# A change to a kernel

A Trainium2 kernel in raw Bass. Each change is traced through the code before it is run; then its result is given, and at the end why.

## The inputs

From the reference program:

~~~python
kernel_name = 'mk_flamingo_gated_d1_seqx_r8_c6b47f'
~~~

The reference program's inputs, by name, type and shape:

~~~text
x: float32 [4, 256, 256]
ctx_1024: float32 [4, 256, 128]
g_xattn: float32 [1]
g_ffn: float32 [1]
L0_xattn_in_proj_w: float32 [256, 128]
L0_xattn_conv_w: float32 [256, 4]
L0_xattn_conv_b: float32 [256]
L0_xattn_x_proj_w: float32 [40, 256]
L0_xattn_dt_proj_w: float32 [256, 8]
L0_xattn_dt_proj_b: float32 [256]
L0_xattn_A_log: float32 [256, 16]
L0_xattn_D: float32 [256]
L0_ffn_w1: float32 [704, 256]
L0_ffn_w2: float32 [704, 256]
L0_ffn_w3: float32 [256, 704]
~~~

## The kernel

This version passes the check below. Parts that the changes do not touch are left out, as marked.

~~~python
from contextlib import ExitStack
import concourse.bass as bass
from concourse import mybir
F32 = mybir.dt.float32
BF16 = mybir.dt.bfloat16
ALU = mybir.AluOpType
ACT = mybir.ActivationFunctionType
AX_X = mybir.AxisListType.X
P = 128
NB = 4
L = 256
DM = 128
DI = 256
EH = DI // P
DS = 16
DR = 8
DC = 4
H = 704
HC = 6
HF = H // P
HL = H - HF * P
KD = L // P
NG = 4
NGRP = DS // NG
TPB = NGRP * EH
NT = NB * TPB
QW = 512
LN_EPS = 1e-5
Q_EPS = 1e-8
N_DECAY = 3
N_STATE = 3
N_PROD = 3
N_CREP = 2
N_WARM = 14
LAG = 2
HALVED = list(range(NT - 2))
C_CONVW, C_CONVB, C_DTB, C_ALOG, C_D = 0, DC, DC + 1, DC + 2, DC + 2 + DS
NPAR = C_D + 1
BC = 2 * DS
DT0 = 3 * BC
def schedule():
    before, middle, after = ([[] for _ in range(NT + 16)] for _ in range(3))
    for b, s in ((1, -2), (2, 2), (3, 5)):
        if b > 1:
            after[s] += [("in", b, 0)]
            before[s + 1] += [("tap", b, 0)]
            after[s + 1] += [("taps", b, 0)]
            before[s + 2] += [("conv_tanh", b, 0), ("silu_conv", b, 0)]
        after[s + 2] += [("rows", b, 0)]
        before[s + 3] += [("split_rows", b, 0), ("rest_rows", b, 0)]
        after[s + 3] += [("dt", b, 0)]
        before[s + 4] += [("abs_dt", b, 0), ("relu_dt", b, 0)]
    after[2] += [("softplus_log", 1, 0)]
    before[3] += [("softplus_sum", 1, 0), ("delta_u", 1, 0)]
    after[9] += [("softplus_log", 2, 0)]
    before[10] += [("softplus_sum", 2, 0), ("delta_u", 2, 0)]
    after[0] += [("stats", 0, 0)]
    after[1] += [("stats", 1, 0), ("rstd", 0, 0)]
    before[2] += [("ln_shift", 0, 0)]
    for i in range(3):
        after[i] += [("abs_w", i, 0)]
    after[3] += [("gamma", 0, 0)]
    before[4] += [("thresholds", 0, 0)]
    after[5] += [("quant", 0, 0)]
    after[7] += [("quant", 1, 0)]
    after[8] += [("quant", 2, 0)]
    for b, s in enumerate((4, 8, 13, 21)):
        after[s] += [("z_half", b, 0), ("z_tanh", b, 0)]
        before[s + 1] += [("gate", b, 0)]
    for b in range(NB):
        s = TPB * (b + 1) + 2
        before[s] += [("mix", b, 0)]
        after[s] += [("mix_t", b, 0), ("x1", b, 0), ("rstd2", b, 0)]
        middle[s + 1] += [("shift2", b, 0)]
        after[s + 1] += [("z2", b, 0), ("z2_t", b, 0), ("z2_hi", b, 0), ("z2_rest", b, 0)]
        before[s + 2] += [("z2_mid", b, 0), ("z2_lo", b, 0)]
        for h in range(HC):
            after[s + 2 + h] += [("up", b, h)]
        for h in range(HC):
            before[s + 3 + h] += [("up_tanh", b, h)]
            middle[s + 3 + h] += [("hidden", b, h)]
            after[s + 3 + h] += [("down", b, h)]
        middle[s + 4 + HC - 1] += [("out", b, 0)]
    return before, middle, after
def gated_ssm_ffn_kernel(nc, x, ctxT, gains, winT, par, xwT, dtwT, w1T, w2T, w3T, out):
    before, middle, after = schedule()
    with ExitStack() as es:
        def sb(name, shape, dt=F32):
            return es.enter_context(nc.sbuf_tensor(name, shape, dt))
        def psum(name, cols):
            return es.enter_context(nc.psum_tensor(name, [P, cols], F32))
        def sem(name):
            return es.enter_context(nc.semaphore(name))
        par_sb = sb("par_sb", [P, EH, NPAR])
        half_conv = sb("half_conv", [P, EH, DC + 1])
        a_neg = sb("a_neg", [P, EH, DS])
        a_exp = sb("a_exp", [P, EH, DS])
        gains_sb = sb("gains_sb", [P, 2])
        tanh_g = sb("tanh_g", [P, 2])
        half_tanh_g = sb("half_tanh_g", [P, 2])
        win_sb = sb("win_sb", [P, DI])
        ctx_sb = sb("ctx_sb", [P, NB, L])
# ... lines 103 to 117 left out
        row_of3 = sb("row_of3", [3 * BC, BC], BF16)
        pick = sb("pick", [3 * BC, BC, P], BF16)
        conv = sb("conv", [P, NB, EH, L])
        conv_t = sb("conv_t", [P, NB, EH, L])
        u_sb = sb("u_sb", [P, NB, EH, L])
        dt_low = sb("dt_low", [P, NB, L])
        bc_parts = sb("bc_parts", [3 * BC, NB, L], BF16)
        bc_rest = sb("bc_rest", [3 * BC, NB, L])
        bc_mid = sb("bc_mid", [3 * BC, NB, L], BF16)
        dt_x = sb("dt_x", [P, NB, EH, L])
        dt_abs = sb("dt_abs", [P, NB, EH, L])
        dt_ln = sb("dt_ln", [P, NB, EH, L])
        delta = sb("delta", [P, NB, EH, L])
        du = sb("du", [P, NB, EH, L])
# ... lines 132 to 139 left out
        ln_rstd = sb("ln_rstd", [P, NB * KD])
        ln_shift = sb("ln_shift", [P, NB * KD])
        minus_half = sb("minus_half", [P, NB * KD])
        z_half, z_tanh, gate = dt_x, conv_t, dt_ln
        y_d = sb("y_d", [P, EH, L])
        mixed = sb("mixed", [P, EH, L])
        x1_sb = sb("x1_sb", [P, 2, KD, L])
        st2 = sb("st2", [P, NB * KD, 6])
# ... lines 148 to 156 left out
        up_tanh = sb("up_tanh", [P, 2, L])
        hidden = sb("hidden", [P, 2, HC, L])
        ps_b = psum("ps_b", 2 * QW)
        ps_db = psum("ps_db", 2 * QW)
        ps_c = psum("ps_c", QW)
        ps_y = psum("ps_y", QW)
        ps_w0 = psum("ps_w0", QW)
        ps_w1 = psum("ps_w1", QW)
        ld_par, ld_win, ld_ctx0, ld_ctx, ld_xw, ld_dtw = (sem(n) for n in (
            "ld_par", "ld_win", "ld_ctx0", "ld_ctx", "ld_xw", "ld_dtw"))
        ld_g, ld_x, ld_w1, ld_w2, ld_w3, ld_w3l = (sem(n) for n in (
            "ld_g", "ld_x", "ld_w1", "ld_w2", "ld_w3", "ld_w3l"))
        ident_ready, rows_ready, const_ready = sem("ident_ready"), sem("rows_ready"), sem("const_ready")
        pool_init = sem("pool_init")
        pick_ready = sem("pick_ready")
        half_conv_ready, a_exp_ready, a_ready = sem("half_conv_ready"), sem("a_exp_ready"), sem("a_ready")
        zeros_ready, prod_half_done = sem("zeros_ready"), sem("prod_half_done")
        xw_ready, decay_zeroed = sem("xw_ready"), sem("decay_zeroed")
        tanh_g_ready, half_g_ready = sem("tanh_g_ready"), sem("half_g_ready")
        in_done, tap_done, conv_step = sem("in_done"), sem("tap_done"), sem("conv_step")
        conv_tanh_done, u_done = sem("conv_tanh_done"), sem("u_done")
        rows_done, dt_low_done, bc_hi_done = sem("rows_done"), sem("dt_low_done"), sem("bc_hi_done")
        bc_rest_done, bc_mid_done, bc_lo_done = sem("bc_rest_done"), sem("bc_mid_done"), sem("bc_lo_done")
        dt_done, dt_relu_done, dt_abs_done = sem("dt_done"), sem("dt_relu_done"), sem("dt_abs_done")
        dt_exp_done, dt_ln_done = sem("dt_exp_done"), sem("dt_ln_done")
        delta_done, du_done = sem("delta_done"), sem("du_done")
# ... lines 183 to 189 left out
        z_half_done, z_tanh_done, gate_done = sem("z_half_done"), sem("z_tanh_done"), sem("gate_done")
        y_d_done, mixed_done, mixed_t_done = sem("y_d_done"), sem("mixed_done"), sem("mixed_t_done")
# ... lines 192 to 197 left out
        def unit_end(b):
            return min(b, 2) + 1
        UNITS = (slice(0, 1), slice(1, 2), slice(2, NB))
        def in_bank(b):
            return (ps_w0, ps_y, ps_w0, ps_w1)[b]
        def up_bank(b, h):
            return ps_c if b == NB - 1 and h % 2 else ps_w0
        block = es.enter_context(nc.Block())
        @block.sync
        def _(sp):
            sp.dma_start(ctx_sb[:, 0, :], ctxT[:, 0, :]).then_inc(ld_ctx0, 16)
            sp.dma_start(win_sb[:], winT).then_inc(ld_win, 16)
            sp.dma_start(par_sb[:], par.rearrange("(h p) c -> p h c", p=P)).then_inc(ld_par, 16)
            sp.dma_start(ctx_sb[:, 1:NB, :], ctxT[:, 1:NB, :]).then_inc(ld_ctx, 16)
            sp.dma_start(xw_in[:], xwT.rearrange("(h p) c -> p h c", p=P)).then_inc(ld_xw, 16)
            sp.dma_start(dtw_sb[DT0:DT0 + DR, :], dtwT).then_inc(ld_dtw, 16)
            sp.dma_start(x_sb[:], x.rearrange("b (t p) d -> p b t d", p=P)).then_inc(ld_x, 16)
            sp.dma_start(gains_sb[:], gains.partition_broadcast(P)).then_inc(ld_g, 16)
            sp.dma_start(w_up_in[:, 0], w1T.rearrange("(k p) h -> p k h", p=P)).then_inc(ld_w1, 16)
            sp.dma_start(w_up_in[:, 1], w2T.rearrange("(k p) h -> p k h", p=P)).then_inc(ld_w2, 16)
            sp.dma_start(w_down_in[:, 0:HF, :],
                         w3T[0:HF * P, :].rearrange("(c p) d -> p c d", p=P)).then_inc(ld_w3, 16)
            sp.dma_start(w_down_in[0:HL, HF, :], w3T[HF * P:H, :]).then_inc(ld_w3l, 16)
            for b in range(NB):
                for t in range(KD):
                    sp.wait_ge(out_done, KD * b + t + 1)
                    sp.dma_start(out[b, t * P:(t + 1) * P, :], x_sb[:, b, t, :]).then_inc(stored, 16)
            sp.wait_ge(stored, 16 * NB * KD)
        @block.gpsimd
        def _(pool):
# ... lines 228 to 242 left out
            def delta_u(unit):
                bs = UNITS[unit]
                pool.wait_ge(delta_done, unit + 1)
                pool.wait_ge(u_done, EH * bs.stop)
                nc.gpsimd.tensor_tensor(du[:, bs], delta[:, bs], u_sb[:, bs], ALU.mult).then_inc(du_done, 1)
# ... lines 248 to 258 left out
            def own_steps(steps):
                for what, b, h in steps:
                    if what == "delta_u":
                        delta_u(b)
                    elif what == "rstd":
                        pool.wait_ge(ve_done, 1)
                        pool.wait_ge(const_ready, 2)
                        nc.gpsimd.tensor_tensor(ln_rstd[:], ln_ve[:], minus_half[:],
                                                ALU.pow).then_inc(rstd_done, 1)
                    elif what == "rstd2":
                        c = slice(KD * b, KD * b + KD)
                        pool.wait_ge(ve2_done, b + 1)
                        nc.gpsimd.tensor_tensor(rstd2[:, c], ve2[:, c], minus_half[:, c],
                                                ALU.pow).then_inc(rstd2_done, 1)
                    elif what == "z2_lo":
                        pool.wait_ge(mid_done, b + 1)
                        if b > 0:
                            pool.wait_ge(up_done, HC * b)
                        nc.gpsimd.tensor_tensor(z2_lo[:], z2_rest[:], z2_mid[:],
                                                ALU.subtract).then_inc(lo_done, 1)
# ... lines 279 to 282 left out
                own_steps(after[s])
        @block.scalar
        def _(act):
            def conv_tap(b):
                act.wait_ge(in_done, EH * (b + 1))
                if b == 0:
                    act.wait_ge(half_conv_ready, 1)
                for e in range(EH):
                    nc.scalar.activation(conv[:, b, e, :], in_bank(b)[:, e * L:(e + 1) * L], ACT.Identity,
                                         bias=half_conv[:, e, DC:DC + 1],
                                         scale=half_conv[:, e, DC - 1:DC]).then_inc(tap_done, 1)
            def conv_tanh(b):
                for e in range(EH):
                    act.wait_ge(conv_step, EH * (DC - 1) * (b + 1) - EH + e + 1)
                    nc.scalar.activation(conv_t[:, b, e, :], conv[:, b, e, :],
                                         ACT.Tanh).then_inc(conv_tanh_done, 1)
            def split_rows(b):
                act.wait_ge(rows_done, b + 1)
                nc.scalar.activation(dt_low[DT0:DT0 + DR, b, :], ps_w1[DT0:DT0 + DR, 0:L],
                                     ACT.Copy).then_inc(dt_low_done, 1)
                nc.scalar.activation(bc_parts[:, b, :], ps_w1[0:3 * BC, 0:L],
                                     ACT.Copy).then_inc(bc_hi_done, 1)
# ... lines 305 to 309 left out
            def relu_dt(b):
                for e in range(EH):
                    nc.scalar.activation(dt_x[:, b, e, :], ps_w0[:, e * L:(e + 1) * L], ACT.Relu,
                                         bias=par_sb[:, e, C_DTB:C_DTB + 1]).then_inc(dt_relu_done, 1)
# ... lines 314 to 337 left out
                                     ps_c[:].rearrange("p (n l) -> p n l", n=2), ACT.Copy).then_inc(c_rep_done, 1)
            def own_steps(steps):
                for what, b, h in steps:
                    if what == "tap":
                        conv_tap(b)
                    elif what == "conv_tanh":
                        conv_tanh(b)
                    elif what == "split_rows":
                        split_rows(b)
# ... lines 347 to 376 left out
                                                 scale=ln_half[:, c:c + 1]).then_inc(z_half_done, 1)
                    elif what == "z_tanh":
                        act.wait_ge(z_half_done, EH * (b + 1))
                        act.wait_ge(u_done, EH * (b + 1))
                        nc.scalar.activation(z_tanh[:, b], z_half[:, b], ACT.Tanh).then_inc(z_tanh_done, 1)
                    elif what == "z2":
                        act.wait_ge(shift2_done, b + 1)
                        if b > 0:
# ... lines 385 to 407 left out
            act.wait_ge(rows_ready, 1)
            nc.scalar.activation(pick[:, 0:DS], row_of3[:, 0:DS, None].to_broadcast([3 * BC, DS, P]),
                                 ACT.Copy).then_inc(pick_ready, 1)
            conv_tap(0)
            nc.scalar.activation(a_exp[:], par_sb[:, :, C_ALOG:C_ALOG + DS], ACT.Exp).then_inc(a_exp_ready, 1)
            conv_tap(1)
            conv_tanh(0)
            act.wait_ge(ld_g, 16)
            nc.scalar.activation(tanh_g[:], gains_sb[:], ACT.Tanh).then_inc(tanh_g_ready, 1)
# ... lines 417 to 434 left out
                own_steps(after[s])
        @block.vector
        def _(dve):
            def conv_taps(b):
                dve.wait_ge(tap_done, EH * (b + 1))
                done = EH * (DC - 1) * b
                for k in range(1, DC):
                    for e in range(EH):
                        if k > 1:
                            dve.wait_ge(conv_step, done - EH + 1)
                        nc.vector.scalar_tensor_tensor(
                            out=conv[:, b, e, k:L], in0=in_bank(b)[:, e * L:(e + 1) * L - k],
                            scalar=half_conv[:, e, DC - 1 - k:DC - k], in1=conv[:, b, e, k:L],
                            op0=ALU.mult, op1=ALU.add).then_inc(conv_step, 1)
                        done += 1
            def silu_conv(b):
                for e in range(EH):
                    dve.wait_ge(conv_tanh_done, EH * b + e + 1)
                    nc.vector.scalar_tensor_tensor(out=u_sb[:, b, e, :], in0=conv_t[:, b, e, :], scalar=1.0,
                                                   in1=conv[:, b, e, :], op0=ALU.add,
                                                   op1=ALU.mult).then_inc(u_done, 1)
            def rest_rows(b):
                dve.wait_ge(bc_hi_done, b + 1)
                nc.vector.tensor_tensor(bc_rest[:, b, :], ps_w1[0:3 * BC, 0:L], bc_parts[:, b, :],
                                        ALU.subtract).then_inc(bc_rest_done, 1)
                dve.wait_ge(bc_rest_done, b + 1)
                low = slice(2 * BC, 3 * BC)
                nc.vector.tensor_copy(bc_mid[low, b, :], bc_rest[low, b, :]).then_inc(bc_mid_done, 1)
                nc.vector.tensor_copy(bc_parts[BC:2 * BC, b, :],
                                      bc_rest[BC:2 * BC, b, :]).then_inc(bc_mid_done, 1)
                dve.wait_ge(bc_mid_done, 2 * b + 1)
                nc.vector.tensor_tensor(bc_parts[low, b, :], bc_rest[low, b, :], bc_mid[low, b, :],
                                        ALU.subtract).then_inc(bc_lo_done, 1)
            def softplus_sum(unit):
                bs = UNITS[unit]
                dve.wait_ge(dt_ln_done, unit + 1)
                dve.wait_ge(dt_relu_done, EH * bs.stop)
                nc.vector.tensor_tensor(delta[:, bs], dt_x[:, bs], dt_ln[:, bs], ALU.add).then_inc(delta_done, 1)
            def scan_tile(t, between):
                b, g, e = t // TPB, (t % TPB) // EH, t % EH
                grp = t // EH
# ... lines 476 to 495 left out
                        decay[t % N_DECAY][:].rearrange("p n l -> p (n l)")[:, q * QW:(q + 1) * QW],
                        ps_db[:, q * QW:(q + 1) * QW], 0.0, ALU.mult, ALU.add).then_inc(scan_done, 1)
            nc.vector.memset(zeros[:], 0.0).then_inc(zeros_ready, 1)
            dve.wait_ge(ld_par, 16)
            nc.vector.tensor_scalar(half_conv[:], par_sb[:, :, C_CONVW:C_CONVW + DC + 1], 0.5, None,
                                    ALU.mult).then_inc(half_conv_ready, 1)
            dve.wait_ge(ld_xw, 16)
            for k in range(3):
                nc.vector.tensor_copy(xw_sb[:, :, k * BC:(k + 1) * BC], xw_in[:, :, 0:BC]).then_inc(xw_ready, 1)
            nc.vector.tensor_copy(xw_sb[:, :, DT0:DT0 + DR], xw_in[:, :, BC:BC + DR]).then_inc(xw_ready, 1)
            for i in range(N_DECAY):
                nc.vector.memset(decay[i][:, :, 0:1], 0.0).then_inc(decay_zeroed, 1)
            def own_steps(steps):
                for what, b, h in steps:
                    if what == "taps":
                        conv_taps(b)
                    elif what == "silu_conv":
                        silu_conv(b)
                    elif what == "rest_rows":
                        rest_rows(b)
                    elif what == "softplus_sum":
                        softplus_sum(b)
                    elif what == "stats":
                        dve.wait_ge(ld_x, 16)
                        cs = range(b * NB * KD // 2, (b + 1) * NB * KD // 2)
# ... lines 521 to 562 left out
                    elif what == "quant":
# ... lines 564 to 569 left out
                        for rows, cs in ((P, slice(0, HF)), (HL, slice(HF, HC))):
                            nc.vector.scalar_tensor_tensor(
                                out=w_down_q[0:rows, cs], in0=w_down_in[0:rows, cs], scalar=thr[0:rows, 2:3],
                                in1=below[0:rows, cs], op0=ALU.is_gt, op1=ALU.subtract).then_inc(quant_done, 1)
                    elif what == "gate":
                        dve.wait_ge(z_tanh_done, b + 1)
                        nc.vector.scalar_tensor_tensor(out=gate[:, b], in0=z_tanh[:, b], scalar=1.0,
                                                       in1=z_half[:, b], op0=ALU.add,
                                                       op1=ALU.mult).then_inc(gate_done, 1)
                    elif what == "mix":
                        dve.wait_ge(sum_done, TPB * (b + 1))
                        for e in range(EH):
                            nc.vector.scalar_tensor_tensor(
                                out=y_d[:, e, :], in0=u_sb[:, b, e, :], scalar=par_sb[:, e, C_D:C_D + 1],
                                in1=ps_y[:, e * L:(e + 1) * L], op0=ALU.mult, op1=ALU.add).then_inc(y_d_done, 1)
                        dve.wait_ge(y_d_done, EH * (b + 1))
                        dve.wait_ge(gate_done, b + 1)
                        if b > 0:
                            dve.wait_ge(mixed_t_done, b)
                        nc.vector.scalar_tensor_tensor(
                            out=mixed[:], in0=y_d[:], scalar=tanh_g[:, 0:1], in1=gate[:, b],
                            op0=ALU.mult, op1=ALU.mult).then_inc(mixed_done, 1)
                    elif what == "x1":
                        dve.wait_ge(mixed_t_done, b + 1)
# ... lines 594 to 625 left out
                    elif what == "out":
                        dve.wait_ge(down_done, b + 1)
                        for t in range(KD):
                            nc.vector.scalar_tensor_tensor(
                                out=x_sb[:, b, t, :], in0=ps_w1[:, t * L:(t + 1) * L],
                                scalar=half_tanh_g[:, 1:2], in1=x1_sb[:, b % 2, t, :],
                                op0=ALU.mult, op1=ALU.add).then_inc(out_done, 1)
            dve.wait_ge(half_conv_ready, 1)
            conv_taps(0)
            dve.wait_ge(a_exp_ready, 1)
            nc.vector.tensor_scalar(a_neg[:], a_exp[:], -1.0, None, ALU.mult).then_inc(a_ready, 1)
            silu_conv(0)
            conv_taps(1)
            rest_rows(0)
            silu_conv(1)
            dve.wait_ge(dt_abs_done, EH)
            for e in range(EH):
                nc.vector.tensor_scalar(dt_x[:, 0, e, :], ps_w0[:, e * L:(e + 1) * L],
                                        par_sb[:, e, C_DTB:C_DTB + 1], 0.0, ALU.add,
                                        ALU.max).then_inc(dt_relu_done, 1)
            softplus_sum(0)
            dve.wait_ge(delta_done, 1)
            nc.vector.tensor_tensor(du[:, 0], delta[:, 0], u_sb[:, 0], ALU.mult).then_inc(du_done, 1)
            dve.wait_ge(tanh_g_ready, 1)
# ... lines 650 to 656 left out
                own_steps(after[s])
        @block.tensor
        def _(pe):
            def project_in(b):
                if b < 2:
                    pe.wait_ge(ld_ctx0 if b == 0 else ld_ctx, 16)
                elif b == 2:
                    pe.wait_ge(dt_relu_done, EH * b)
                else:
                    pe.wait_ge(bc_rest_done, b)
                for e in range(EH):
                    nc.tensor.matmul(in_bank(b)[:, e * L:(e + 1) * L], win_sb[:, e * P:(e + 1) * P],
                                     ctx_sb[:, b, :], start=True, stop=True).then_inc(in_done, 1)
            def rows_bc_dt(b):
                if b == 0:
                    pe.wait_ge(xw_ready, 4)
                else:
                    pe.wait_ge(bc_rest_done, b)
                    if b == 2:
                        pe.wait_ge(thr_step, 2)
                    if b == 3:
                        pe.wait_ge(conv_step, EH * (DC - 1) * (b + 1))
                for e in range(EH):
                    pe.wait_ge(u_done, EH * b + e + 1)
                    last = nc.tensor.matmul(ps_w1[0:DT0 + DR, 0:L], xw_sb[:, e, :], u_sb[:, b, e, :],
                                            start=(e == 0), stop=(e == EH - 1))
                last.then_inc(rows_done, 1)
            def project_dt(b):
                if b == 0:
                    pe.wait_ge(ld_dtw, 16)
                else:
                    pe.wait_ge(dt_relu_done, EH * b)
                pe.wait_ge(dt_low_done, b + 1)
                if b > 0:
                    pe.wait_ge(conv_step, EH * (DC - 1) * (b + 1))
                for e in range(EH):
                    last = nc.tensor.matmul(ps_w0[:, e * L:(e + 1) * L],
                                            dtw_sb[DT0:DT0 + DR, e * P:(e + 1) * P],
                                            dt_low[DT0:DT0 + DR, b, :], start=True, stop=True)
                last.then_inc(dt_done, 1)
            def spread_b(grp):
                b, g = grp // NGRP, grp % NGRP
                if g == 0:
                    pe.wait_ge(bc_mid_done, 2 * (b + 1))
                    pe.wait_ge(bc_lo_done, b + 1)
                if grp == 0:
                    pe.wait_ge(pick_ready, 1)
                else:
                    pe.wait_ge(db_done, 2 * EH * grp)
                for n in range(NG):
                    last = nc.tensor.matmul(ps_b[:, n * L:(n + 1) * L], pick[:, NG * g + n, :],
                                            bc_parts[:, b, :], start=True, stop=True)
                last.then_inc(b_rep_done, 1)
            def spread_c(grp, half):
                b, g = grp // NGRP, grp % NGRP
                if g == 0 and half == 0 and b > 0:
                    pe.wait_ge(bc_mid_done, 2 * (b + 1))
                    pe.wait_ge(bc_lo_done, b + 1)
                if grp == 0 and half == 0:
                    pe.wait_ge(pick_ready, 2)
                else:
                    pe.wait_ge(c_rep_done, 2 * grp + half)
                if b > 0 and (g, half) == (2, 0):
                    pe.wait_ge(x1_done, b)
                if b > 0 and (g, half) == (2, 1):
                    pe.wait_ge(rest_done, b)
                for n in range(2):
                    last = nc.tensor.matmul(ps_c[:, n * L:(n + 1) * L], pick[:, DS + NG * g + 2 * half + n, :],
                                            bc_parts[:, b, :], start=True, stop=True)
                last.then_inc(c_psum_done, 1)
            def sum_states(t):
                b, g, e = t // TPB, (t % TPB) // EH, t % EH
                if t in HALVED:
                    pe.wait_ge(prod_half_done, HALVED.index(t) + 1)
                else:
                    pe.wait_ge(prod_done, t + 1)
                left = NG // 2 if t in HALVED else NG
                if t % TPB == 0:
                    pe.wait_ge(conv_step, EH * (DC - 1) * 2) if b == 0 else pe.wait_ge(y_d_done, EH * b)
                for n in range(left):
                    last = nc.tensor.matmul(ps_y[:, e * L:(e + 1) * L], ident[:], prod[t % N_PROD][:, n, :],
                                            start=(t % TPB == 0 and n == 0),
                                            stop=(t % TPB == TPB - 1 and n == left - 1), skip_group_check=True)
                last.then_inc(sum_done, 1)
            def own_steps(steps):
                for what, b, h in steps:
                    if what == "in":
                        project_in(b)
                    elif what == "rows":
                        rows_bc_dt(b)
                    elif what == "dt":
# ... lines 748 to 813 left out
            pe.wait_ge(zeros_ready, 1)
            for i in range(N_WARM):
                nc.tensor.matmul(ps_w1[:], zeros[:, 0:P], zeros[:], start=True, stop=True)
            pe.wait_ge(ld_win, 16)
            project_in(0)
            project_in(1)
            rows_bc_dt(0)
            project_dt(0)
            spread_b(0)
            spread_c(0, 0)
            spread_c(0, 1)
            for s in range(len(after)):
                own_steps(before[s])
                if s % 2 == 0 and s < NT:
                    if s > 0:
                        spread_b(s // 2)
                        spread_c(s // 2, 1)
                if s == 0:
                    pe.wait_ge(ident_ready, 1)
                if LAG <= s < NT + LAG:
                    sum_states(s - LAG)
                if s % 2 == 1 and s + 1 < NT:
                    spread_c((s + 1) // 2, 0)
                own_steps(after[s])
def kernel(**inputs):
    import numpy as np
# ... lines 840 to 842 left out
    pre = "L0_xattn_"
    xw = a[pre + "x_proj_w"]
    arrays = {
        "x": a["x"],
        "ctxT": a["ctx_1024"].transpose(2, 0, 1),
        "gains": np.concatenate([a["g_xattn"], a["g_ffn"]]),
        "winT": a[pre + "in_proj_w"].T,
        "par": np.concatenate([a[pre + "conv_w"], a[pre + "conv_b"][:, None], a[pre + "dt_proj_b"][:, None],
                               a[pre + "A_log"], a[pre + "D"][:, None]], axis=1),
        "xwT": np.concatenate([xw[DR:], xw[:DR]], axis=0).T,
        "dtwT": a[pre + "dt_proj_w"].T,
        "w1T": a["L0_ffn_w1"].T,
# ... lines 855 to 859 left out
    for name, v in arrays.items():
        v = np.ascontiguousarray(v)
        ins[f"in_{name}"] = v
        args.append(nc.dram_tensor(f"in_{name}", v.shape, mybir.dt.from_np(v.dtype), kind="ExternalInput").ap())
    out = nc.dram_tensor("out_0", (NB, L, L), F32, kind="ExternalOutput").ap()
# ... lines 865 to 868 left out
~~~

## The check

Each version is built for the chip and then run in the instruction-level simulator with its race detector on. The run must end, and the outputs must be finite and agree with the reference within bounds. A version can fail by a data race, a semaphore race, a deadlock, NaN or inf, wrong values, a read of memory that it has not written, or a refusal by the build. The simulator fills memory that was never written with NaN and refuses most reads of bytes that still belong to an earlier tile.

## Change 1, to the kernel above

~~~diff
--- before.py
+++ after.py
@@ -28,61 +28,60 @@
 LN_EPS = 1e-5
 Q_EPS = 1e-8
 N_DECAY = 3
-N_STATE = 3
+N_STATE = 4
 N_PROD = 3
-N_CREP = 2
+N_CREP = 3
 N_WARM = 14
 LAG = 2
-HALVED = list(range(NT - 2))
-C_CONVW, C_CONVB, C_DTB, C_ALOG, C_D = 0, DC, DC + 1, DC + 2, DC + 2 + DS
+HALVED = [t for t in range(TPB, NT - 2) if t % 2 == 1]
+C_CONVB, C_DTB, C_ALOG, C_D = 0, 1, 2, 2 + DS
 NPAR = C_D + 1
 BC = 2 * DS
 DT0 = 3 * BC
 def schedule():
     before, middle, after = ([[] for _ in range(NT + 16)] for _ in range(3))
-    for b, s in ((1, -2), (2, 2), (3, 5)):
+    for b, s in ((1, -2), (2, 3), (3, 6)):
         if b > 1:
-            after[s] += [("in", b, 0)]
-            before[s + 1] += [("tap", b, 0)]
-            after[s + 1] += [("taps", b, 0)]
-            before[s + 2] += [("conv_tanh", b, 0), ("silu_conv", b, 0)]
+            after[s] += [("conv", b, 0)]
+            before[s + 1] += [("conv_tanh", b, 0)]
+            middle[s + 1] += [("silu_conv", b, 0)]
         after[s + 2] += [("rows", b, 0)]
-        before[s + 3] += [("split_rows", b, 0), ("rest_rows", b, 0)]
+        before[s + 3] += [("split_rows", b, 0)]
+        middle[s + 3] += [("rest_rows", b, 0)]
         after[s + 3] += [("dt", b, 0)]
         before[s + 4] += [("abs_dt", b, 0), ("relu_dt", b, 0)]
     after[2] += [("softplus_log", 1, 0)]
-    before[3] += [("softplus_sum", 1, 0), ("delta_u", 1, 0)]
-    after[9] += [("softplus_log", 2, 0)]
-    before[10] += [("softplus_sum", 2, 0), ("delta_u", 2, 0)]
+    after[3] += [("softplus_sum", 1, 0), ("delta_u", 1, 0)]
+    after[10] += [("softplus_log", 2, 0)]
+    after[11] += [("softplus_sum", 2, 0), ("delta_u", 2, 0)]
     after[0] += [("stats", 0, 0)]
     after[1] += [("stats", 1, 0), ("rstd", 0, 0)]
-    before[2] += [("ln_shift", 0, 0)]
+    after[2] += [("ln_shift", 0, 0)]
     for i in range(3):
         after[i] += [("abs_w", i, 0)]
     after[3] += [("gamma", 0, 0)]
-    before[4] += [("thresholds", 0, 0)]
+    after[4] += [("thresholds", 0, 0)]
     after[5] += [("quant", 0, 0)]
-    after[7] += [("quant", 1, 0)]
+    after[6] += [("quant", 1, 0)]
     after[8] += [("quant", 2, 0)]
     for b, s in enumerate((4, 8, 13, 21)):
         after[s] += [("z_half", b, 0), ("z_tanh", b, 0)]
-        before[s + 1] += [("gate", b, 0)]
+        after[s + 1] += [("gate", b, 0)]
     for b in range(NB):
-        s = TPB * (b + 1) + 2
+        s = TPB * (b + 1) + (2 if b < NB - 1 else 1)
         before[s] += [("mix", b, 0)]
         after[s] += [("mix_t", b, 0), ("x1", b, 0), ("rstd2", b, 0)]
         middle[s + 1] += [("shift2", b, 0)]
         after[s + 1] += [("z2", b, 0), ("z2_t", b, 0), ("z2_hi", b, 0), ("z2_rest", b, 0)]
         before[s + 2] += [("z2_mid", b, 0), ("z2_lo", b, 0)]
         for h in range(HC):
-            after[s + 2 + h] += [("up", b, h)]
-        for h in range(HC):
-            before[s + 3 + h] += [("up_tanh", b, h)]
-            middle[s + 3 + h] += [("hidden", b, h)]
-            after[s + 3 + h] += [("down", b, h)]
-        middle[s + 4 + HC - 1] += [("out", b, 0)]
+            middle[s + 3 + h] += [("up", b, h)]
+            before[s + 4 + h] += [("up_tanh", b, h)]
+            middle[s + 4 + h] += [("hidden", b, h)]
+            after[s + 4 + h] += [("down", b, h)]
+        middle[s + 5 + HC - 1] += [("out", b, 0)]
     return before, middle, after
-def gated_ssm_ffn_kernel(nc, x, ctxT, gains, winT, par, xwT, dtwT, w1T, w2T, w3T, out):
+def gated_ssm_ffn_kernel(nc, x, ctxT, gains, winT, convT, par, xwT, dtwT, w1T, w2T, w3T, out):
     before, middle, after = schedule()
     with ExitStack() as es:
         def sb(name, shape, dt=F32):
@@ -92,7 +91,9 @@
         def sem(name):
             return es.enter_context(nc.semaphore(name))
         par_sb = sb("par_sb", [P, EH, NPAR])
-        half_conv = sb("half_conv", [P, EH, DC + 1])
+        half_conv_b = sb("half_conv_b", [P, EH, 1])
+        conv_rep = sb("conv_rep", [P, DC, DI])
+        win_tap = sb("win_tap", [P, DC, DI])
         a_neg = sb("a_neg", [P, EH, DS])
         a_exp = sb("a_exp", [P, EH, DS])
         gains_sb = sb("gains_sb", [P, 2])
@@ -118,14 +119,13 @@
         row_of3 = sb("row_of3", [3 * BC, BC], BF16)
         pick = sb("pick", [3 * BC, BC, P], BF16)
         conv = sb("conv", [P, NB, EH, L])
-        conv_t = sb("conv_t", [P, NB, EH, L])
         u_sb = sb("u_sb", [P, NB, EH, L])
         dt_low = sb("dt_low", [P, NB, L])
         bc_parts = sb("bc_parts", [3 * BC, NB, L], BF16)
         bc_rest = sb("bc_rest", [3 * BC, NB, L])
         bc_mid = sb("bc_mid", [3 * BC, NB, L], BF16)
         dt_x = sb("dt_x", [P, NB, EH, L])
-        dt_abs = sb("dt_abs", [P, NB, EH, L])
+        dt_abs = conv
         dt_ln = sb("dt_ln", [P, NB, EH, L])
         delta = sb("delta", [P, NB, EH, L])
         du = sb("du", [P, NB, EH, L])
@@ -140,8 +140,8 @@
         ln_rstd = sb("ln_rstd", [P, NB * KD])
         ln_shift = sb("ln_shift", [P, NB * KD])
         minus_half = sb("minus_half", [P, NB * KD])
-        z_half, z_tanh, gate = dt_x, conv_t, dt_ln
-        y_d = sb("y_d", [P, EH, L])
+        z_half, gate = dt_x, dt_ln
+        z_tanh = sb("z_tanh", [P, EH, L])
         mixed = sb("mixed", [P, EH, L])
         x1_sb = sb("x1_sb", [P, 2, KD, L])
         st2 = sb("st2", [P, NB * KD, 6])
@@ -169,11 +169,12 @@
         ident_ready, rows_ready, const_ready = sem("ident_ready"), sem("rows_ready"), sem("const_ready")
         pool_init = sem("pool_init")
         pick_ready = sem("pick_ready")
-        half_conv_ready, a_exp_ready, a_ready = sem("half_conv_ready"), sem("a_exp_ready"), sem("a_ready")
+        half_conv_b_ready, a_exp_ready, a_ready = sem("half_conv_b_ready"), sem("a_exp_ready"), sem("a_ready")
         zeros_ready, prod_half_done = sem("zeros_ready"), sem("prod_half_done")
         xw_ready, decay_zeroed = sem("xw_ready"), sem("decay_zeroed")
         tanh_g_ready, half_g_ready = sem("tanh_g_ready"), sem("half_g_ready")
-        in_done, tap_done, conv_step = sem("in_done"), sem("tap_done"), sem("conv_step")
+        ld_conv, win_tap_ready, conv_done = sem("ld_conv"), sem("win_tap_ready"), sem("conv_done")
+        gate_step = sem("gate_step")
         conv_tanh_done, u_done = sem("conv_tanh_done"), sem("u_done")
         rows_done, dt_low_done, bc_hi_done = sem("rows_done"), sem("dt_low_done"), sem("bc_hi_done")
         bc_rest_done, bc_mid_done, bc_lo_done = sem("bc_rest_done"), sem("bc_mid_done"), sem("bc_lo_done")
@@ -198,8 +199,8 @@
         def unit_end(b):
             return min(b, 2) + 1
         UNITS = (slice(0, 1), slice(1, 2), slice(2, NB))
-        def in_bank(b):
-            return (ps_w0, ps_y, ps_w0, ps_w1)[b]
+        def conv_bank(b, e):
+            return ((ps_w0, ps_db), (ps_y, ps_y), (ps_w0, ps_w0), (ps_w1, ps_w1))[b][e]
         def up_bank(b, h):
             return ps_c if b == NB - 1 and h % 2 else ps_w0
         block = es.enter_context(nc.Block())
@@ -207,6 +208,7 @@
         def _(sp):
             sp.dma_start(ctx_sb[:, 0, :], ctxT[:, 0, :]).then_inc(ld_ctx0, 16)
             sp.dma_start(win_sb[:], winT).then_inc(ld_win, 16)
+            sp.dma_start(conv_rep[:], convT.partition_broadcast(P)).then_inc(ld_conv, 16)
             sp.dma_start(par_sb[:], par.rearrange("(h p) c -> p h c", p=P)).then_inc(ld_par, 16)
             sp.dma_start(ctx_sb[:, 1:NB, :], ctxT[:, 1:NB, :]).then_inc(ld_ctx, 16)
             sp.dma_start(xw_in[:], xwT.rearrange("(h p) c -> p h c", p=P)).then_inc(ld_xw, 16)
@@ -260,6 +262,17 @@
                 for what, b, h in steps:
                     if what == "delta_u":
                         delta_u(b)
+                    elif what == "softplus_sum":
+                        bs = UNITS[b]
+                        pool.wait_ge(dt_ln_done, b + 1)
+                        pool.wait_ge(dt_relu_done, EH * bs.stop)
+                        nc.gpsimd.tensor_tensor(delta[:, bs], dt_x[:, bs], dt_ln[:, bs],
+                                                ALU.add).then_inc(delta_done, 1)
+                    elif what == "gate":
+                        pool.wait_ge(z_tanh_done, b + 1)
+                        nc.gpsimd.tensor_tensor(gate[:, b], z_tanh[:], z_half[:, b], ALU.mult).then_inc(gate_step, 1)
+                        pool.wait_ge(gate_step, b + 1)
+                        nc.gpsimd.tensor_tensor(gate[:, b], gate[:, b], z_half[:, b], ALU.add).then_inc(gate_done, 1)
                     elif what == "rstd":
                         pool.wait_ge(ve_done, 1)
                         pool.wait_ge(const_ready, 2)
@@ -283,19 +296,14 @@
                 own_steps(after[s])
         @block.scalar
         def _(act):
-            def conv_tap(b):
-                act.wait_ge(in_done, EH * (b + 1))
+            def conv_tanh(b):
                 if b == 0:
-                    act.wait_ge(half_conv_ready, 1)
+                    act.wait_ge(half_conv_b_ready, 1)
                 for e in range(EH):
-                    nc.scalar.activation(conv[:, b, e, :], in_bank(b)[:, e * L:(e + 1) * L], ACT.Identity,
-                                         bias=half_conv[:, e, DC:DC + 1],
-                                         scale=half_conv[:, e, DC - 1:DC]).then_inc(tap_done, 1)
-            def conv_tanh(b):
-                for e in range(EH):
-                    act.wait_ge(conv_step, EH * (DC - 1) * (b + 1) - EH + e + 1)
-                    nc.scalar.activation(conv_t[:, b, e, :], conv[:, b, e, :],
-                                         ACT.Tanh).then_inc(conv_tanh_done, 1)
+                    act.wait_ge(conv_done, EH * b + (e if b == 0 else EH - 1) + 1)
+                    bank = conv_bank(b, e)[:, e * L:(e + 1) * L]
+                    nc.scalar.activation(conv[:, b, e, :], bank, ACT.Identity, bias=half_conv_b[:, e, :])
+                    nc.scalar.activation(bank, bank, ACT.Tanh, bias=half_conv_b[:, e, :]).then_inc(conv_tanh_done, 1)
             def split_rows(b):
                 act.wait_ge(rows_done, b + 1)
                 nc.scalar.activation(dt_low[DT0:DT0 + DR, b, :], ps_w1[DT0:DT0 + DR, 0:L],
@@ -338,9 +346,7 @@
                                      ps_c[:].rearrange("p (n l) -> p n l", n=2), ACT.Copy).then_inc(c_rep_done, 1)
             def own_steps(steps):
                 for what, b, h in steps:
-                    if what == "tap":
-                        conv_tap(b)
-                    elif what == "conv_tanh":
+                    if what == "conv_tanh":
                         conv_tanh(b)
                     elif what == "split_rows":
                         split_rows(b)
@@ -377,8 +383,9 @@
                                                  scale=ln_half[:, c:c + 1]).then_inc(z_half_done, 1)
                     elif what == "z_tanh":
                         act.wait_ge(z_half_done, EH * (b + 1))
-                        act.wait_ge(u_done, EH * (b + 1))
-                        nc.scalar.activation(z_tanh[:, b], z_half[:, b], ACT.Tanh).then_inc(z_tanh_done, 1)
+                        if b > 0:
+                            act.wait_ge(gate_done, b)
+                        nc.scalar.activation(z_tanh[:], z_half[:, b], ACT.Tanh).then_inc(z_tanh_done, 1)
                     elif what == "z2":
                         act.wait_ge(shift2_done, b + 1)
                         if b > 0:
@@ -408,9 +415,8 @@
             act.wait_ge(rows_ready, 1)
             nc.scalar.activation(pick[:, 0:DS], row_of3[:, 0:DS, None].to_broadcast([3 * BC, DS, P]),
                                  ACT.Copy).then_inc(pick_ready, 1)
-            conv_tap(0)
+            act.wait_ge(ld_par, 16)
             nc.scalar.activation(a_exp[:], par_sb[:, :, C_ALOG:C_ALOG + DS], ACT.Exp).then_inc(a_exp_ready, 1)
-            conv_tap(1)
             conv_tanh(0)
             act.wait_ge(ld_g, 16)
             nc.scalar.activation(tanh_g[:], gains_sb[:], ACT.Tanh).then_inc(tanh_g_ready, 1)
@@ -435,22 +441,10 @@
                 own_steps(after[s])
         @block.vector
         def _(dve):
-            def conv_taps(b):
-                dve.wait_ge(tap_done, EH * (b + 1))
-                done = EH * (DC - 1) * b
-                for k in range(1, DC):
-                    for e in range(EH):
-                        if k > 1:
-                            dve.wait_ge(conv_step, done - EH + 1)
-                        nc.vector.scalar_tensor_tensor(
-                            out=conv[:, b, e, k:L], in0=in_bank(b)[:, e * L:(e + 1) * L - k],
-                            scalar=half_conv[:, e, DC - 1 - k:DC - k], in1=conv[:, b, e, k:L],
-                            op0=ALU.mult, op1=ALU.add).then_inc(conv_step, 1)
-                        done += 1
             def silu_conv(b):
                 for e in range(EH):
-                    dve.wait_ge(conv_tanh_done, EH * b + e + 1)
-                    nc.vector.scalar_tensor_tensor(out=u_sb[:, b, e, :], in0=conv_t[:, b, e, :], scalar=1.0,
+                    dve.wait_ge(conv_tanh_done, EH * b + (e if b == 0 else EH - 1) + 1)
+                    nc.vector.scalar_tensor_tensor(out=u_sb[:, b, e, :], in0=conv_bank(b, e)[:, e * L:(e + 1) * L], scalar=1.0,
                                                    in1=conv[:, b, e, :], op0=ALU.add,
                                                    op1=ALU.mult).then_inc(u_done, 1)
             def rest_rows(b):
@@ -465,11 +459,6 @@
                 dve.wait_ge(bc_mid_done, 2 * b + 1)
                 nc.vector.tensor_tensor(bc_parts[low, b, :], bc_rest[low, b, :], bc_mid[low, b, :],
                                         ALU.subtract).then_inc(bc_lo_done, 1)
-            def softplus_sum(unit):
-                bs = UNITS[unit]
-                dve.wait_ge(dt_ln_done, unit + 1)
-                dve.wait_ge(dt_relu_done, EH * bs.stop)
-                nc.vector.tensor_tensor(delta[:, bs], dt_x[:, bs], dt_ln[:, bs], ALU.add).then_inc(delta_done, 1)
             def scan_tile(t, between):
                 b, g, e = t // TPB, (t % TPB) // EH, t % EH
                 grp = t // EH
@@ -496,9 +485,17 @@
                         decay[t % N_DECAY][:].rearrange("p n l -> p (n l)")[:, q * QW:(q + 1) * QW],
                         ps_db[:, q * QW:(q + 1) * QW], 0.0, ALU.mult, ALU.add).then_inc(scan_done, 1)
             nc.vector.memset(zeros[:], 0.0).then_inc(zeros_ready, 1)
+            dve.wait_ge(ld_win, 16)
+            dve.wait_ge(ld_conv, 16)
+            for e in range(EH):
+                cs = slice(e * P, (e + 1) * P)
+                nc.vector.scalar_tensor_tensor(
+                    out=win_tap[:, :, cs], in0=conv_rep[:, :, cs], scalar=0.5,
+                    in1=win_sb[:, None, cs].to_broadcast([P, DC, P]), op0=ALU.mult,
+                    op1=ALU.mult).then_inc(win_tap_ready, 1)
             dve.wait_ge(ld_par, 16)
-            nc.vector.tensor_scalar(half_conv[:], par_sb[:, :, C_CONVW:C_CONVW + DC + 1], 0.5, None,
-                                    ALU.mult).then_inc(half_conv_ready, 1)
+            nc.vector.tensor_scalar(half_conv_b[:], par_sb[:, :, C_CONVB:C_CONVB + 1], 0.5, None,
+                                    ALU.mult).then_inc(half_conv_b_ready, 1)
             dve.wait_ge(ld_xw, 16)
             for k in range(3):
                 nc.vector.tensor_copy(xw_sb[:, :, k * BC:(k + 1) * BC], xw_in[:, :, 0:BC]).then_inc(xw_ready, 1)
@@ -507,14 +504,10 @@
                 nc.vector.memset(decay[i][:, :, 0:1], 0.0).then_inc(decay_zeroed, 1)
             def own_steps(steps):
                 for what, b, h in steps:
-                    if what == "taps":
-                        conv_taps(b)
-                    elif what == "silu_conv":
+                    if what == "silu_conv":
                         silu_conv(b)
                     elif what == "rest_rows":
                         rest_rows(b)
-                    elif what == "softplus_sum":
-                        softplus_sum(b)
                     elif what == "stats":
                         dve.wait_ge(ld_x, 16)
                         cs = range(b * NB * KD // 2, (b + 1) * NB * KD // 2)
@@ -571,23 +564,18 @@
                             nc.vector.scalar_tensor_tensor(
                                 out=w_down_q[0:rows, cs], in0=w_down_in[0:rows, cs], scalar=thr[0:rows, 2:3],
                                 in1=below[0:rows, cs], op0=ALU.is_gt, op1=ALU.subtract).then_inc(quant_done, 1)
-                    elif what == "gate":
-                        dve.wait_ge(z_tanh_done, b + 1)
-                        nc.vector.scalar_tensor_tensor(out=gate[:, b], in0=z_tanh[:, b], scalar=1.0,
-                                                       in1=z_half[:, b], op0=ALU.add,
-                                                       op1=ALU.mult).then_inc(gate_done, 1)
                     elif what == "mix":
                         dve.wait_ge(sum_done, TPB * (b + 1))
                         for e in range(EH):
                             nc.vector.scalar_tensor_tensor(
-                                out=y_d[:, e, :], in0=u_sb[:, b, e, :], scalar=par_sb[:, e, C_D:C_D + 1],
+                                out=ps_y[:, e * L:(e + 1) * L], in0=u_sb[:, b, e, :], scalar=par_sb[:, e, C_D:C_D + 1],
                                 in1=ps_y[:, e * L:(e + 1) * L], op0=ALU.mult, op1=ALU.add).then_inc(y_d_done, 1)
                         dve.wait_ge(y_d_done, EH * (b + 1))
                         dve.wait_ge(gate_done, b + 1)
                         if b > 0:
                             dve.wait_ge(mixed_t_done, b)
                         nc.vector.scalar_tensor_tensor(
-                            out=mixed[:], in0=y_d[:], scalar=tanh_g[:, 0:1], in1=gate[:, b],
+                            out=mixed[:], in0=ps_y[:].rearrange("p (e l) -> p e l", e=EH), scalar=tanh_g[:, 0:1], in1=gate[:, b],
                             op0=ALU.mult, op1=ALU.mult).then_inc(mixed_done, 1)
                     elif what == "x1":
                         dve.wait_ge(mixed_t_done, b + 1)
@@ -630,12 +618,9 @@
                                 out=x_sb[:, b, t, :], in0=ps_w1[:, t * L:(t + 1) * L],
                                 scalar=half_tanh_g[:, 1:2], in1=x1_sb[:, b % 2, t, :],
                                 op0=ALU.mult, op1=ALU.add).then_inc(out_done, 1)
-            dve.wait_ge(half_conv_ready, 1)
-            conv_taps(0)
             dve.wait_ge(a_exp_ready, 1)
             nc.vector.tensor_scalar(a_neg[:], a_exp[:], -1.0, None, ALU.mult).then_inc(a_ready, 1)
             silu_conv(0)
-            conv_taps(1)
             rest_rows(0)
             silu_conv(1)
             dve.wait_ge(dt_abs_done, EH)
@@ -643,7 +628,9 @@
                 nc.vector.tensor_scalar(dt_x[:, 0, e, :], ps_w0[:, e * L:(e + 1) * L],
                                         par_sb[:, e, C_DTB:C_DTB + 1], 0.0, ALU.add,
                                         ALU.max).then_inc(dt_relu_done, 1)
-            softplus_sum(0)
+            dve.wait_ge(dt_ln_done, 1)
+            dve.wait_ge(dt_relu_done, EH)
+            nc.vector.tensor_tensor(delta[:, 0], dt_x[:, 0], dt_ln[:, 0], ALU.add).then_inc(delta_done, 1)
             dve.wait_ge(delta_done, 1)
             nc.vector.tensor_tensor(du[:, 0], delta[:, 0], u_sb[:, 0], ALU.mult).then_inc(du_done, 1)
             dve.wait_ge(tanh_g_ready, 1)
@@ -657,7 +644,7 @@
                 own_steps(after[s])
         @block.tensor
         def _(pe):
-            def project_in(b):
+            def convolve(b):
                 if b < 2:
                     pe.wait_ge(ld_ctx0 if b == 0 else ld_ctx, 16)
                 elif b == 2:
@@ -665,8 +652,14 @@
                 else:
                     pe.wait_ge(bc_rest_done, b)
                 for e in range(EH):
-                    nc.tensor.matmul(in_bank(b)[:, e * L:(e + 1) * L], win_sb[:, e * P:(e + 1) * P],
-                                     ctx_sb[:, b, :], start=True, stop=True).then_inc(in_done, 1)
+                    if b == 0:
+                        pe.wait_ge(win_tap_ready, e + 1)
+                    for k in range(DC):
+                        last = nc.tensor.matmul(conv_bank(b, e)[:, e * L + k:(e + 1) * L],
+                                                win_tap[:, DC - 1 - k, e * P:(e + 1) * P],
+                                                ctx_sb[:, b, 0:L - k], start=(k == 0), stop=(k == DC - 1),
+                                                skip_group_check=True)
+                    last.then_inc(conv_done, 1)
             def rows_bc_dt(b):
                 if b == 0:
                     pe.wait_ge(xw_ready, 4)
@@ -674,8 +667,6 @@
                     pe.wait_ge(bc_rest_done, b)
                     if b == 2:
                         pe.wait_ge(thr_step, 2)
-                    if b == 3:
-                        pe.wait_ge(conv_step, EH * (DC - 1) * (b + 1))
                 for e in range(EH):
                     pe.wait_ge(u_done, EH * b + e + 1)
                     last = nc.tensor.matmul(ps_w1[0:DT0 + DR, 0:L], xw_sb[:, e, :], u_sb[:, b, e, :],
@@ -687,8 +678,6 @@
                 else:
                     pe.wait_ge(dt_relu_done, EH * b)
                 pe.wait_ge(dt_low_done, b + 1)
-                if b > 0:
-                    pe.wait_ge(conv_step, EH * (DC - 1) * (b + 1))
                 for e in range(EH):
                     last = nc.tensor.matmul(ps_w0[:, e * L:(e + 1) * L],
                                             dtw_sb[DT0:DT0 + DR, e * P:(e + 1) * P],
@@ -732,7 +721,7 @@
                     pe.wait_ge(prod_done, t + 1)
                 left = NG // 2 if t in HALVED else NG
                 if t % TPB == 0:
-                    pe.wait_ge(conv_step, EH * (DC - 1) * 2) if b == 0 else pe.wait_ge(y_d_done, EH * b)
+                    pe.wait_ge(u_done, EH * 2) if b == 0 else pe.wait_ge(mixed_done, b)
                 for n in range(left):
                     last = nc.tensor.matmul(ps_y[:, e * L:(e + 1) * L], ident[:], prod[t % N_PROD][:, n, :],
                                             start=(t % TPB == 0 and n == 0),
@@ -740,8 +729,8 @@
                 last.then_inc(sum_done, 1)
             def own_steps(steps):
                 for what, b, h in steps:
-                    if what == "in":
-                        project_in(b)
+                    if what == "conv":
+                        convolve(b)
                     elif what == "rows":
                         rows_bc_dt(b)
                     elif what == "dt":
@@ -814,9 +803,8 @@
             pe.wait_ge(zeros_ready, 1)
             for i in range(N_WARM):
                 nc.tensor.matmul(ps_w1[:], zeros[:, 0:P], zeros[:], start=True, stop=True)
-            pe.wait_ge(ld_win, 16)
-            project_in(0)
-            project_in(1)
+            convolve(0)
+            convolve(1)
             rows_bc_dt(0)
             project_dt(0)
             spread_b(0)
@@ -824,15 +812,17 @@
             spread_c(0, 1)
             for s in range(len(after)):
                 own_steps(before[s])
-                if s % 2 == 0 and s < NT:
-                    if s > 0:
-                        spread_b(s // 2)
-                        spread_c(s // 2, 1)
                 if s == 0:
                     pe.wait_ge(ident_ready, 1)
-                if LAG <= s < NT + LAG:
+                if LAG <= s <= NT:
                     sum_states(s - LAG)
+                own_steps(middle[s])
+                if s == NT:
+                    sum_states(NT - 1)
+                if s % 2 == 0 and 0 < s < NT:
+                    spread_c(s // 2, 1)
                 if s % 2 == 1 and s + 1 < NT:
+                    spread_b((s + 1) // 2)
                     spread_c((s + 1) // 2, 0)
                 own_steps(after[s])
 def kernel(**inputs):
@@ -847,8 +837,9 @@
         "ctxT": a["ctx_1024"].transpose(2, 0, 1),
         "gains": np.concatenate([a["g_xattn"], a["g_ffn"]]),
         "winT": a[pre + "in_proj_w"].T,
-        "par": np.concatenate([a[pre + "conv_w"], a[pre + "conv_b"][:, None], a[pre + "dt_proj_b"][:, None],
-                               a[pre + "A_log"], a[pre + "D"][:, None]], axis=1),
+        "convT": a[pre + "conv_w"].T,
+        "par": np.concatenate([a[pre + "conv_b"][:, None], a[pre + "dt_proj_b"][:, None], a[pre + "A_log"],
+                               a[pre + "D"][:, None]], axis=1),
         "xwT": np.concatenate([xw[DR:], xw[:DR]], axis=0).T,
         "dtwT": a[pre + "dt_proj_w"].T,
         "w1T": a["L0_ffn_w1"].T,
~~~

### Trace

1. Hunks in order.
- Constants: N_STATE 4, N_CREP 3, HALVED only odd tiles from 9; par loses the taps.
- schedule(): conv(2), conv(3) in after[3], after[6]; silu_conv and rest_rows to middle; softplus_sum, delta_u, gate, thresholds to after; up to middle; FFN steps one later; last mix at step 33.
- Buffers: half_conv_b, conv_rep, win_tap, z_tanh added; conv_t, y_d gone; dt_abs = conv.
- Semaphores: ld_conv, win_tap_ready, conv_done, gate_step, half_conv_b_ready replace in_done, tap_done, conv_step, half_conv_ready.
- conv_bank: (ps_w0, ps_db), ps_y, ps_w0, ps_w1. SP loads conv_rep.
- Pool gets softplus_sum and gate.
- ACT conv_tanh reads the bank twice and writes tanh back; z_tanh has one slot.
- DVE builds win_tap, loses the taps, reads tanh from PSUM in silu_conv, writes y_d into ps_y.
- PE convolves in PSUM, drops conv_step waits, reorders spreads, sums and middle. Host passes convT.

2. Arithmetic of the convolution. For k, the output is columns e*L+k to (e+1)*L, input `ctx_sb[:, b, 0:L - k]`, weight `win_tap[:, DC - 1 - k]`. k=0: 256 columns with tap 3; k=3: 253 columns with tap 0. This is the causal form of the removed taps. win_tap holds 0.5 * w * win, and bias is half_conv_b, so (tanh(h)+1)*h keeps its value.

3. Accumulation bits. k=0 starts and covers 256 columns, so k=1..3 add. For b=1, e=1 also starts in ps_y and clears the bank's bits, but e=0's group has ended. In ps_y, tile 0 starts and tile 1 does not; tile 0's start clears the bank, so tile 1 overwrites columns 256:512. That holds after engine writes too, which by the Trainium skill's PSUM page leave the bits alone.

4. First reads. win_tap waits ld_win 16 and ld_conv 16; PE waits win_tap_ready 1, then 2, for b=0, and queue order carries 2 to b=1. ACT's a_exp now has `act.wait_ge(ld_par, 16)`. half_conv_b is waited for at b=0. convT sits in the same place in the signature and the array dict. All sources have a writer.

5. conv_tanh: the Identity has no increment; does silu_conv see conv? DVE waits on the following Tanh of the same ScalarE queue. The skill calls that queue strict FIFO, and the kernel's own counts, such as `bc_mid_done, 2 * b + 1`, already take completion in order on an engine. The in-place Tanh reads and writes the same elements, after an Identity that only reads. Closed with that model; it is a residual risk.

6. Bank sharing for b=0: PE fills ps_w0, increments conv_done to 1, then goes to ps_db; ACT works on ps_w0, then ps_db after conv_done 2; DVE reads ps_w0 at conv_tanh_done 1 while ACT is in ps_db. Disjoint banks. For b=1, ACT waits for 4 and DVE for conv_tanh_done 4, so ps_y has one user at a time. sum_states(0) waits u_done 4.

7. b=2 in ps_w0: PE waits dt_relu_done 4, covering dt(1) readers. dt(2) waits dt_low_done 3, behind rows(2), behind u_done 6, so silu_conv(2) has left ps_w0. For b=3 in ps_w1: bc_rest_done 3 covers split_rows(2) and rest_rows(2).

8. rows(3) in ps_w1. The wait `conv_step, 24` is removed. What remains for e=0 is u_done 2*3+0+1 = 7. The matmul then writes ps_w1[0:104, 0:256] while silu_conv(3), e=1, may read ps_w1[:, 256:512]: one bank. u_done 8 is waited only before e=1's matmul. Is there another order? rows(3) sits in after[8]; silu_conv(3) sits in middle[7], inside DVE's tile 7. At the end of step 7 PE runs spread_b(4), which waits db_done 2*2*4 = 16, that is both marks of each of tiles 0 to 7. If `between` runs ahead of tile 7's last db mark, silu_conv(3) is ordered before rows(3). If it runs after, this wait does not order it. scan_tile's lines are left out. sum_states(6) waits prod_done 7, and spread_c(4, 1) waits c_rep_done 9; their producers are left out too.

9. Distance on the possible bad order: after db_done 16, PE still issues four matmuls of spread_b(4), two of spread_c(4, 0), four of sum_states(6), then two of spread_c(4, 1) with a wait on an ACT copy, before rows(3). DVE has two 256-column ops. An overlap needs a late conv_tanh(3). The place is possible, not certain.

10. dt_abs = conv. abs_dt(b) follows dt_done, which follows u_done 2(b+1), so silu_conv(b) has read conv[:, b]. abs_dt and softplus_log are partly left out; neither is guessed at.

11. Gate on Pool: z_tanh(b) waits gate_done b, so the one slot is free. The product goes to gate, gate_step b+1 is waited for, then z_half is added. gate = dt_ln: unit sums of units 1 and 2 precede on Pool at after[3] and after[11], gates at 5, 9, 14, 22; unit 0's delta was on DVE, before tile 0, and the z_half wait line is left out. Operands are all SBUF, legal for GpSimd.

12. mix: sum_done 8(b+1), then ps_y is input and output of DVE with u_sb in SBUF: one PSUM input, fp32. y_d_done is waited before mixed. PE's next first sum waits mixed_done b, which covers both the writes and the read of ps_y. For b=3, tile 31 is summed at step 32 and mix comes at 33.

13. spread_b(g) at odd s waits db_done up to tile s, which DVE reaches with ps_b already filled at s-2 or before. conv(3) at PE after[6] waits rest_rows(2) at DVE middle[6]; rows(2) at after[5] waits silu_conv(2) at middle[4] and thr_step from after[4]. up at s+3+h precedes up_tanh at s+4+h; z2_lo of the next batch, at s+10 (s+9 for batch 3), follows the last up at s+8. The last step is 33+10 = 43, inside 48 lists. No cycle shows.

14. HALVED: odd tiles 9 to 29 use `HALVED.index(t) + 1`; others wait prod_done t+1 and sum four parts. product is partly left out. SBUF: conv_rep 4 KiB, win_tap 4, one more state and C copy about 4 each, against conv_t 8 and dt_abs 8; z_tanh replaces y_d. Growth is near zero.

15. Weighing: the riskiest access is rows(3)'s write to ps_w1 beside silu_conv(3), e=1. If it fails, it fails as a bank conflict. The likeliest closing line is `pe.wait_ge(db_done, 2 * EH * grp)` for group 4, with a full PE step in between. Apart from step 5's residual risk, everything else closes on printed waits or is left out. The forecast is a pass, with that conflict as the main doubt.

Verdict before the run: it passes the check (chance of passing: 62 in 100).

### Result

The version failed with a data race.

~~~text
PsumBankConflict: PSUM bank conflict (core 0): PE WRITE(ps_w1) and the earlier DVE READ(ps_w1) both use PSUM bank 7, partitions 0-31, and nothing orders them: the earlier instruction is DVE instruction #96 and engine PE is only synchronized with DVE instructions through #95.
Prior Instruction I-959 : DVE TensorScalarPtr wait:S[conv_tanh_done]>=8 out=[dt.float32@u_sb_set+1792:[[2048, 128], [1, 256]]] in=[dt.float32@ps_w1_set+256:[[512, 128], [1, 256]], 1, dt.float32@conv_set+1792:[[2048, 128], [1, 256]]] op0=AluOpType.add reverse0=False op1=AluOpType.mult reverse1=False apply_transpose=False is_tensor_scalar_addr=False is_scalar_tensor_tensor=True is_tensor_tensor_scan=False negate_second_output=False  update:S[u_done]++1
Current Instruction I-1570 :  PE Matmult wait:S[u_done]>=7 out=[dt.float32@ps_w1_set:[[512, 104], [1, 256]]] in=[dt.float32@u_sb_set+1536:[[2048, 128], [1, 256]], dt.float32@xw_sb_set:[[208, 128], [1, 104]]] start_tensor_calc=True stop_tensor_calc=False tile_size=(128, 128) tile_position=(0, 0) 
~~~

## Trying a fix

Step 8 found this. I-959 is `silu_conv(3)`, e=1, whose increment makes `u_done` 8; I-1570 is `rows_bc_dt(3)`, e=0, whose wait asks for 7. The repair must supply 8 before either matmul, where change 1 dropped the `conv_step` wait.

~~~diff
--- before.py
+++ after.py
@@ -668,4 +668,6 @@
                     if b == 2:
                         pe.wait_ge(thr_step, 2)
+                    if b == 3:
+                        pe.wait_ge(u_done, EH * (b + 1))
                 for e in range(EH):
                     pe.wait_ge(u_done, EH * b + e + 1)
~~~

With `u_done` at 8, both DVE reads of the tanh in `ps_w1` precede the first write of `rows_bc_dt(3)`. PE already had to reach 8 before e=1, so no new dependency and no space is added, and no deadlock follows. The other batches convolve outside `ps_w1`. The doubt lies in later steps the first message may have hidden: the in-place `ps_y` mix, the shifted feed-forward steps, and left-out lines. A pass is likelier than not. Chance of passing: 77 in 100.

The patched version passed the check.

The run confirms the cause and the cure in the simulator; the patched version was not run on a chip. The convolution stays in PSUM. What is given up is an overlap of batch 3's first matmul in `rows_bc_dt` with the e=1 half of `silu_conv(3)`. "no new dependency" is false: the e=0 matmul now waits for 8 where it waited for 7. No printed line shows another place to mend.

## Why change 1 failed

The Trainium skill's PSUM page decides: order is needed per bank and 32-partition quadrant, so disjoint columns do not help. Before the change, the `conv_step` wait of 24 covered the taps' bank reads, and `silu_conv` read SBUF. If the accesses overlap in time on a chip, the page gives PSUM_COLLISION, status 1004 and mostly wrong data for the reader, which would spoil `u_sb`; that was not run.

The trace in hindsight. Step 8 had the pair and the count, then left open whether `db_done` 16 orders it. Step 9 measured distance in issued matmuls and DVE ops, which is no ordering, and step 15 promoted `pe.wait_ge(db_done, 2 * EH * grp)` to "likeliest closing line" with nothing printed to support it. The message refutes this: that wait left the e=1 read unordered. With no printed line closing the pair, and the lines that place `between` in tile 7 left out, the forecast should have leaned to a failure with a bank conflict on ps_w1.

The hunk that removed `if b == 3:` with its conv_step wait was the signal. While silu_conv read conv_t in SBUF, a per-half u_done beside that wait was enough; the change moved the last bank read into silu_conv. Steps 6 and 7 asked for whole-bank release elsewhere and hold on recount.

To carry over. When a change moves an operand from SBUF into a PSUM bank, recheck every wait that guards another engine's next access to that bank: the last access to any column of the bank, in the quadrants that both touch, must be ordered before it, by that wait or by another. Many instructions issued in between do not replace a wait.
